# A change to a kernel

A Trainium2 kernel in raw Bass for eight cores. Each change is traced through the code before it is run; then its result is given, and at the end why.

## The inputs

From the reference program:

~~~python
kernel_name = 'mk_macaron_d2_jaxref_1024_60a23d'
~~~

The reference program's inputs, by name, type and shape, before any split over the cores:

~~~text
L0_attn_resid: float32 [8, 2048, 1024]
L0_attn_norm_w: float32 [1024]
L0_attn_skip_w: float32 [2048, 1024]
L0_attn_in_w: float32 [2048, 1024]
L0_attn_conv_w: float32 [2048, 4]
L0_attn_conv_b: float32 [2048]
L0_attn_wd1: float32 [64, 2048]
L0_attn_wd2: float32 [2048, 64]
L0_attn_wd2_b: float32 [2048]
L0_attn_wb: float32 [16, 2048]
L0_attn_wc: float32 [16, 2048]
L0_attn_A_log: float32 [2048, 16]
L0_attn_W_D: float32 [2048]
L0_attn_out_w: float32 [1024, 2048]
L0_ffn_w_freq_real: float32 [1024, 1024]
L0_ffn_w_freq_imag: float32 [1024, 1024]
L0_ffn_bias: float32 [1024]
L1_attn_w_qkv: float32 [1024, 3072]
L1_attn_b_qkv: float32 [3072]
L1_attn_w_proj: float32 [1024, 1024]
L1_attn_b_proj: float32 [1024]
L1_attn_bias_table: float32 [225, 16]
L1_ffn_W_r: float32 [1024, 1024]
L1_ffn_W_k: float32 [1024, 1024]
L1_ffn_W_v: float32 [1024, 1024]
L1_ffn_mu_r: float32 [1024]
L1_ffn_mu_k: float32 [1024]
~~~

## The kernel

This version passes the check below. Parts that the changes do not touch are left out, as marked.

~~~python
import collections
import contextlib
import numpy as np
import ml_dtypes
import concourse.bass as bass
import concourse.mybir as mybir
from concourse.bass_utils import run_bass_kernel_spmd
F32 = mybir.dt.float32
BF16 = mybir.dt.bfloat16
AF = mybir.ActivationFunctionType
ALU = mybir.AluOpType
AX = mybir.AxisListType
NPBF = ml_dtypes.bfloat16
D = 1024
T = 2048
E = 2048
NC = 8
EPS = 1e-5
CW = (416, 416, 416, 416, 384)
C0 = (0, 416, 832, 1248, 1664)
TBW = (104, 104, 104, 104, 96)
LO5 = (8, 0, 0, 0, 0)
W5 = (408, 416, 416, 416, 392)
W6 = (408, 416, 416, 416, 393)
NCH = 5
WMAX = 416
NSLOT = 7
Phase = collections.namedtuple("Phase", "kind c units o lo w sub")
def attn_blocks(c):
    return [(b * 104, min(104, W5[c] - b * 104)) for b in range(4)]
def list_phases():
    out = []
    count = collections.Counter()
    def add(kind, c, units, lo, width, sub=""):
        out.append(Phase(kind, c, units, count[kind], lo, width, sub))
        count[kind] += 1
    def front(c):
        n = CW[c]
        add("LD", c, 8, 0, n)
        add("NM", c, 8, 0, n, "plainF")
        add("FF", c, 16, 0, n, "F")
        add("NM", c, 9, 0, n, "rms")
        add("IN", c, 38, 0, n)
        add("BC", c, 3, 0, n)
        add("DL", c, 20, 0, n)
# ... lines 46 to 71 left out
PHASES, STAGES = list_phases()
S_TAIL = 10
S_TOK = 256 + S_TAIL
def unit_times(ph, u):
    k = ph.kind
    if k == "NM":
        return (1.0, 0.1) if u < 4 else (1.2, 1.2)
    if k == "RK":
        return (2.0, 0.0 if u < 16 else 1.55)
    return {"LD": (1.1, 0.0), "FF": (2.0, 0.35), "IN": (2.0, 2.2), "BC": (1.0, 0.0),
            "DL": (1.75, 1.15), "OU": (2.0, 0.3), "QK": (1.85, 0.0), "VV": (2.6, 0.0),
            "AT": (1.9, 1.0), "PJ": (2.0, 0.65)}[k]
def make_plan():
    plan = []
    for st, (i0, i1) in enumerate(STAGES):
        c = st - 1
        times = [unit_times(p, u) for p in PHASES[i0:i1] for u in range(p.units)]
        if not 0 <= c < NCH:
            plan += [(c, 0)] * len(times)
            continue
# ... lines 92 to 98 left out
        for x in want:
            run += x
            upto = min(S_TOK, int(round(run)))
            plan.append((c, upto - done))
            done = upto
        assert done == S_TOK
    return plan
PLAN = make_plan()
def build_program():
    nc = bass.Bass("TRN2", target_bir_lowering=False)
    def din(name, shape, dt=F32):
        return nc.dram_tensor(name, shape, dt, kind="ExternalInput").ap()
    def scratch(name, shape, dt):
        return nc.dram_tensor(name, shape, dt, kind="Internal").ap()
    x_in = din("x_in", [D, T])
    out_t = nc.dram_tensor("out", [D, T], F32, kind="ExternalOutput").ap()
    CC = din("CC", [D, D], BF16)
    SS = din("SS", [D, D], BF16)
# ... lines 117 to 119 left out
    W_ALL = din("W_ALL", [52, 128, 2048])
# ... lines 121 to 131 left out
    Q_OH = din("Q_OH", [225, 64], BF16)
    EW24 = din("EW24", [24, 104], BF16)
    BK16 = din("BK16", [16, 16, 104], BF16)
    IDN = din("IDN", [128, 128], BF16)
# ... lines 136 to 138 left out
    U_IN, U_OUT, U_RKV, U_QKV, U_PJ = 0, 16, 24, 36, 48
# ... lines 140 to 149 left out
    with contextlib.ExitStack() as st_:
        EE = st_.enter_context
        def sb(name, shape, dt=F32):
            return EE(nc.sbuf_tensor(name, shape, dt))
        def sem(name):
            return EE(nc.semaphore(name))
        AR_N = 26816
        arena = sb("arena", [128, AR_N])
        a_off = [0]
        def carve(words):
            a0 = a_off[0]
            a_off[0] += words
            assert a_off[0] <= AR_N, a_off
            return arena[:, a0:a0 + words]
# ... lines 164 to 174 left out
        f_Cb, f_Sb, f_Wr, f_Wi, f_P, f_Q = (
            arena[:, 4096 * k:4096 * k + 4096].bitcast(BF16) for k in range(6))
        xF = sb("xF", [128, 8, WMAX])
        xG = sb("xG", [128, 8, 420])
        bAB = sb("bAB", [128, 16, WMAX], BF16)
        bA, bB = bAB[:, 0:8, :], bAB[:, 8:16, :]
# ... lines 181 to 185 left out
        rb = xnb
        stg = sb("stg", [128, 4, 420])
        s1, s2, s3 = sb("s1", [128, 420]), sb("s2", [128, 420]), sb("s3", [128, 420])
        yraw = sb("yraw", [128, 2, WMAX], BF16)
        ones_k = sb("ones_k", [128, 128], BF16)
# ... lines 191 to 227 left out
        smx = sb("smx", [128, 2, 4])
        cast_buf = [dflat[:, 0:4096].bitcast(BF16).rearrange("p (u m) -> p u m", m=2048),
                    xG.rearrange("p c t -> p (c t)")[:, 0:3072].bitcast(BF16)
                    .rearrange("p (u m) -> p u m", m=2048),
                    bAB.rearrange("p c t -> p (c t)")[:, 0:6144]
                    .rearrange("p (u m) -> p u m", m=2048)]
        cin = [dtb[:, k, :] for k in (0, 1)]
        acc = [dtb[:, k, :] for k in (2, 3)]
        tcv = [dtb[:, k, :] for k in (4, 5)]
        tsk = [dtb[:, k, :] for k in (6, 7)]
        sgs = [dtb[:, 8, 208 * k:208 * k + 208].bitcast(BF16) for k in (0, 1)]
        est = [dtb[:, k, :] for k in (0, 1)]
        dls = [dtb[:, k, :] for k in (2, 3, 4, 5)]
        dxs = [dtb[:, 6, 208 * k:208 * k + 208].bitcast(BF16) for k in (0, 1)]
        dxt = [dtb[:, 7 + 2 * k, 0:256].bitcast(BF16) for k in (0, 1)]
        xls = [dtb[:, k, :] for k in (0, 1, 2, 3)]
        pex = [dtb[:, k, 0:416].rearrange("p (h t) -> p h t", h=4) for k in (0, 1)]
        pbf = [dtb[:, 2, 208 * k:208 * k + 208].bitcast(BF16).rearrange("p (h t) -> p h t", h=4)
               for k in (0, 1)]
        ptb = [dtb[:, 3, 208 * k:208 * k + 208].bitcast(BF16).rearrange("p (h t) -> p h t", h=4)
               for k in (0, 1)]
        bk = [EE(nc.psum_tensor(f"bk{i}", [128, 512], F32)) for i in range(3)]
        bs = [EE(nc.psum_tensor(f"bs{i}", [128, 512], F32)) for i in range(4)]
        by = EE(nc.psum_tensor("by", [128, 512], F32))
        i_c, i_g, i_v, i_a, i_p, i_q = (sem(n) for n in ("i_c", "i_g", "i_v", "i_a", "i_p", "i_q"))
        f_c, f_l, f_m, f_e, f_n, f_o, f_s = (
            sem(n) for n in ("f_c", "f_l", "f_m", "f_e", "f_n", "f_o", "f_s"))
        cl = [sem(f"cl{k}") for k in range(3)]
        cs = [sem(f"cs{k}") for k in range(3)]
        wl = [sem(f"wl{k}") for k in range(NSLOT)]
        x_up = sem("x_up")
        xf_l, xg_l, xf_s = sem("xf_l"), sem("xg_l"), sem("xf_s")
        o_s = sem("o_s")
        st_c = sem("st_c")
        st_p = sem("st_p")
        ln_s, ln_v, ln_l, ln_r, ln_d, ln_n = (
            sem(n) for n in ("ln_s", "ln_v", "ln_l", "ln_r", "ln_d", "ln_n"))
        rm_q, rm_l, rm_r, rm_x, rm_p = (sem(n) for n in ("rm_q", "rm_l", "rm_r", "rm_x", "rm_p"))
        mx_0, mx_d, mx_k, mx_z = sem("mx_0"), sem("mx_d"), sem("mx_k"), sem("mx_z")
        ff_p = sem("ff_p")
        ip_p, ip_s, sg_v, cv_v, cv_t, x1_v, d1_p = (
            sem(n) for n in ("ip_p", "ip_s", "sg_v", "cv_v", "cv_t", "x1_v", "d1_p"))
        ip_c, ip_h = sem("ip_c"), sem("ip_h")
        st_sg = [sem("st_sg0"), sem("st_sg1")]
        st_x1 = sem("st_x1")
        bc_e, bc_p, bc_b, bc_d, st_cc = (sem(n) for n in ("bc_e", "bc_p", "bc_b", "bc_d", "st_cc"))
        dl_p, dl_e, dl_l, dl_x, dl_t, dl_o = (
            sem(n) for n in ("dl_p", "dl_e", "dl_l", "dl_x", "dl_t", "dl_o"))
        st_dl = [sem(f"st_dl{k}") for k in range(4)]
        st_dx = [sem(f"st_dx{k}") for k in range(2)]
        ou_p = sem("ou_p")
        rk_p, rk_t, rk_k, rk_s, rk_v = (sem(n) for n in ("rk_p", "rk_t", "rk_k", "rk_s", "rk_v"))
        qk_p, qk_e, vv_p, vv_e = (sem(n) for n in ("qk_p", "qk_e", "vv_p", "vv_e"))
        at_s, at_m, at_e, at_u, at_r, at_w, at_t, at_c, at_o, at_y = (
            sem(n) for n in ("at_s", "at_m", "at_e", "at_u", "at_r", "at_w", "at_t", "at_c",
                             "at_o", "at_y"))
        pj_p = sem("pj_p")
        cy_v = sem("cy_v")
        s_l = [sem("s_l0"), sem("s_l1")]
        s_cr = sem("s_cr")
        s_b, s_e, s_h, s_hc, s_z, s_y, s_yr, s_g = (
            sem(n) for n in ("s_b", "s_e", "s_h", "s_hc", "s_z", "s_y", "s_yr", "s_g"))
        free_before = {}
        bank_of = {}
        freed = [None, None, None]
        def use_bank(key, b, by_sem, value):
            free_before[key] = freed[b]
            bank_of[key] = b
            freed[b] = (by_sem, value)
        units_of = []
        ring_at = {}
        def use_unit(key, src, by_sem, value, at):
            ring_at[key] = len(units_of)
            units_of.append((src, by_sem, value, at))
        up_base = {}
        n_up = n_nm = at_unit = 0
        for ph in PHASES:
            k, o = ph.kind, ph.o
            if k in ("FF", "OU", "PJ", "RK"):
                up_base[k, o] = n_up
                n_up += 8
            if k in ("LD", "FF", "OU", "PJ"):
                use_bank(("mean", n_nm), 2, ln_n, 8 * (n_nm + 1))
            if k == "NM":
                use_bank(("sq", o), 0, ln_n, 8 * (o + 1))
                n_nm += 1
            for m in range(16 if k in ("FF", "OU") else 0):
                if m < 8:
                    use_bank((k, o, m), (1, 0)[m % 2], x_up, up_base[k, o] + m + 1)
                    if k == "FF":
                        use_unit((k, o, m), ("M", m), ff_p, 8 * o + m + 1, at_unit + 2 * m + 1)
                    else:
                        use_unit((k, o, m), ("W", U_OUT + m), ou_p, 8 * o + m + 1,
                                 at_unit + 2 * m + 1)
            if k == "IN":
                use_bank(("d1", o), 2, bc_e, o + 1)
                for m in range(16):
                    use_bank((k, o, m, 0), 1, ip_c, 16 * o + m + 1)
                    use_bank((k, o, m, 1), 0, sg_v, 16 * o + m + 1)
                    use_unit((k, o, m), ("W", U_IN + m), ip_p, 32 * o + 2 * m + 2,
                             at_unit + 2 * m + 1)
            if k == "BC":
                use_bank((k, o), 1, bc_b, o + 1)
            if k == "DL":
                for m in range(16):
                    use_bank((k, o, m), (0, 1)[m % 2], dl_e, 16 * o + m + 1)
                    use_bank((k, o, m, "t"), 2, dl_o, 16 * o + m + 1)
            if k == "RK":
                for m in range(24):
                    if m == 16 and ph.sub == "a":
                        use_bank(("mean", n_nm), 2, ln_n, 8 * (n_nm + 1))
                    if m < 8:
                        use_bank((k, o, m), (1, 0, 2)[m % 3], rk_t, 8 * o + m + 1)
                    elif m < 16:
                        use_bank((k, o, m), (1, 0, 2)[m % 3], rk_k, 8 * o + m - 8 + 1)
                    else:
# ... lines 344 to 370 left out
        def wait_bank(e, key):
            if free_before[key] is not None:
                e.wait_ge(free_before[key][0], free_before[key][1])
            return bk[bank_of[key]]
        def wait_unit(e, key):
            u = ring_at[key]
            e.wait_ge(wl[u % NSLOT], 16 * (u // NSLOT + 1))
            return ring[u % NSLOT]
        def pe_mean(e, nm, m, width, go=None):
            if m == 0:
                wait_bank(e, ("mean", nm))
            e.wait_ge(st_c, 8 * nm + m + 1)
            e.matmul(out=bk[2][:, 0:width], lhsT=ones_k[:, :], rhs=bA[:, m, 0:width],
                     start=m == 0, stop=m == 7)
        def pe_load(e, ph, nm):
            for m in range(8):
                if m >= 3:
                    pe_mean(e, nm, m - 3, ph.w)
                yield
# ... lines 390 to 403 left out
        def pe_ffn(e, ph, nm):
            o, n = ph.o, ph.w
            for m in range(8):
                b = wait_bank(e, (ph.kind, o, m))
                wv = wait_unit(e, (ph.kind, o, m)).rearrange("p (h c m) -> p h c m", h=2, c=8)
                for hl in range(2):
                    for kc in range(8):
                        if m == 0 and hl == 0:
                            e.wait_ge(ln_n, 8 * (nm - 1) + kc + 1)
                        h = e.matmul(out=b[:, 0:n], lhsT=wv[:, hl, kc, :], rhs=bC[:, kc, 0:n],
                                     start=hl == 0 and kc == 0, stop=hl == 1 and kc == 7)
# ... lines 415 to 420 left out
        def pe_in(e, ph, nm):
            o, n = ph.o, ph.w
            for m in range(19):
                if m < 16:
                    wv = wait_unit(e, ("IN", o, m)).rearrange("p (h c m) -> p h c m", h=2, c=8)
                for hl in range(2):
                    if m < 16:
                        b = wait_bank(e, ("IN", o, m, 1 - hl))
                        for kc in range(8):
                            if m == 0 and hl == 0:
                                e.wait_ge(ln_n, 8 * (nm - 1) + kc + 1)
                            h = e.matmul(out=b[:, 0:n], lhsT=wv[:, 1 - hl, kc, :],
                                         rhs=bC[:, kc, 0:n], start=kc == 0, stop=kc == 7)
# ... lines 434 to 445 left out
        def pe_bc(e, ph):
            o, tb = ph.o, TBW[ph.c]
            yield
            e.wait_ge(bc_e, o + 1)
            b = wait_bank(e, ("BC", o)).bitcast(BF16)
            for k in range(4):
                h = e.transpose(out=b[0:tb, 96 * k:96 * k + 96], in_=dbc[:, tb * k:tb * k + tb],
                                identity=idn[0:96, 0:96])
            h.then_inc(bc_p, 1)
            yield
            yield
# ... lines 457 to 489 left out
        def pe_mix(e, ph, nm):
            o, n = ph.o, ph.w
            for m in range(24):
# ... lines 493 to 504 left out
                h.then_inc(rk_p, 1)
                if m >= 19 and ph.sub == "a":
                    pe_mean(e, nm, m - 19, W5[ph.c])
                yield
        def pe_qk(e, ph, nm):
            o, n = ph.o, ph.w
            for m in range(16):
                b = wait_bank(e, ("QK", o, m))
                wv = wait_unit(e, ("QK", o, m // 2)).rearrange("p (h c m) -> p h c m", h=2, c=8)
                for kc in range(8):
                    if m == 0:
                        e.wait_ge(ln_n, 8 * (nm - 1) + kc + 1)
                    h = e.matmul(out=b[:, 0:n], lhsT=wv[:, m % 2, kc, :], rhs=bC[:, kc, 0:n],
                                 start=kc == 0, stop=kc == 7)
                h.then_inc(qk_p, 1)
                yield
# ... lines 521 to 581 left out
        def pe_proj(e, ph, nm):
            o, n = ph.o, ph.w
            for m in range(8):
                b = wait_bank(e, ("PJ", o, m))
                wv = wait_unit(e, ("PJ", o, m // 2)).rearrange("p (h c m) -> p h c m", h=2, c=8)
                for kc in range(8):
                    h = e.matmul(out=b[:, 0:n], lhsT=wv[:, m % 2, kc, :], rhs=bC[:, kc, 0:n],
                                 start=kc == 0, stop=kc == 7)
                h.then_inc(pj_p, 1)
                if m >= 3:
                    pe_mean(e, nm, m - 3, W6[ph.c])
                yield
        def pe_layers(e):
            nm = 0
            for ph in PHASES:
                k = ph.kind
                if k == "LD":
                    yield from pe_load(e, ph, nm)
                if k == "NM":
                    yield from pe_norm(e, ph)
                    nm += 1
# ... lines 603 to 622 left out
        def pe_scan(e, c):
            n, tb = CW[c], TBW[c]
            for t in range(S_TOK):
# ... lines 626 to 649 left out
                                     start=(j + q) % 16 == 0, stop=(j + q) % 16 == 15)
                    h.then_inc(s_y, 1)
                yield
        def act_stat(e, x, nm, m, lo, width, sem_in, value):
            e.wait_ge(sem_in, value)
            e.copy(out=bA[:, m, 0:width], in_=x[:, m, lo:lo + width])
            e.activation(out=bB[:, m, 0:width], in_=x[:, m, lo:lo + width],
                         func=AF.Square).then_inc(st_c, 1)
        def wait_front_done(e, fronts):
            if fronts:
                e.wait_ge(dl_x, 16 * fronts)
                e.wait_ge(st_x1, 256 * fronts)
        def wait_front_stored(e, fronts):
            if fronts:
                for k in range(4):
                    e.wait_ge(st_dl[k], 64 * fronts)
                for k in range(2):
                    e.wait_ge(st_dx[k], 128 * fronts)
                    e.wait_ge(st_sg[k], 128 * fronts)
        def act_load(e, ph, nm, fronts):
            wait_front_done(e, fronts)
            for m in range(8):
                act_stat(e, xF, nm, m, 0, ph.w, xf_l, 16 * (ph.c + 1))
                yield
        def act_norm(e, ph, last_up):
            o, n = ph.o, ph.w
            if last_up is not None:
                act_stat(e, xF if ph.sub == "rms" else xG, o, 7, ph.lo, n, x_up, last_up)
            yield
            yield
            e.wait_ge(st_p, o + 1)
            e.activation(out=s1[:, 0:n], in_=bk[2][:, 0:n], func=AF.Square).then_inc(ln_s, 1)
            yield
            e.wait_ge(ln_v, o + 1)
            e.activation(out=s3[:, 0:n], in_=s2[:, 0:n], func=AF.Ln,
                         bias=csts[:, 0:1]).then_inc(ln_l, 1)
            e.wait_ge(ln_l, o + 1)
            e.activation(out=bk[0][:, 0:n], in_=s3[:, 0:n], func=AF.Exp,
                         scale=-0.5).then_inc(ln_r, 1)
            yield
            if ph.sub == "rms":
                e.wait_ge(rm_q, 2 * (ph.c + 1))
                e.activation(out=s3[:, 0:n], in_=s1[:, 0:n], func=AF.Ln,
                             bias=csts[:, 0:1]).then_inc(rm_l, 1)
                e.wait_ge(rm_l, ph.c + 1)
                e.activation(out=s3[:, 0:n], in_=s3[:, 0:n], func=AF.Exp,
                             scale=-0.5).then_inc(rm_r, 1)
            for _ in range(ph.units - 4):
                yield
        def act_resid16(e, ph, nm, x, lo, width, fronts):
            for u in range(16):
                if u == 2 and ph.kind == "OU":
                    wait_front_done(e, fronts)
                if u >= 2 and u % 2 == 0:
                    act_stat(e, x, nm, u // 2 - 1, lo, width, x_up,
                             up_base[ph.kind, ph.o] + u // 2)
                yield
        def act_in(e, ph, nm):
            o, n = ph.o, ph.w
            e.wait_ge(rm_p, 8 * (o + 1))
            e.wait_ge(ln_n, 8 * nm)
            for m in range(19):
                if m < 16:
                    b = bk[bank_of["IN", o, m, 1]]
                    e.wait_ge(ip_p, 32 * o + 2 * m + 1)
                    e.activation(out=tsk[m % 2][:, 0:n], in_=b[:, 0:n], func=AF.Tanh,
                                 scale=0.5).then_inc(ip_s, 1)
                if 1 <= m <= 16:
                    e.wait_ge(cv_v, 4 * (16 * o + m))
                    if m >= 3:
                        e.wait_ge(x1_v, 16 * o + m - 2)
                    e.activation(out=tcv[(m - 1) % 2][:, 0:n], in_=acc[(m - 1) % 2][:, 0:n],
                                 func=AF.Tanh).then_inc(cv_t, 1)
                yield
                if m < 16:
                    b = bk[bank_of["IN", o, m, 0]]
                    if m >= 2:
                        e.wait_ge(cv_v, 4 * (16 * o + m - 1))
                    e.copy(out=cin[m % 2][:, 0:3], in_=cvc[:, m, :]).then_inc(ip_h, 1)
                    e.wait_ge(ip_p, 32 * o + 2 * m + 2)
                    e.copy(out=cin[m % 2][:, 3:3 + n], in_=b[:, 0:n])
                    e.wait_ge(ip_h, 16 * o + m + 1)
                    e.copy(out=cvc[:, m, :], in_=b[:, n - 3:n]).then_inc(ip_c, 1)
                yield
        def act_bc(e, ph):
            o, tb = ph.o, TBW[ph.c]
            e.wait_ge(d1_p, o + 1)
            if o:
                e.wait_ge(st_cc, 16 * o)
            e.copy(out=dbc[:, 0:ph.w], in_=bk[2][0:96, 0:ph.w]).then_inc(bc_e, 1)
            yield
            e.wait_ge(bc_p, o + 1)
            b = bk[bank_of["BC", o]].bitcast(BF16)
            e.copy(out=btT[ph.c % 2][0:tb, :, :],
                   in_=b[0:tb, 0:384].rearrange("p (k j) -> p k j", k=4)).then_inc(bc_b, 1)
            yield
            yield
        def act_delta(e, ph):
            o, n, tb = ph.o, ph.w, TBW[ph.c]
            for u in range(20):
# ... lines 750 to 762 left out
                if 0 <= j < 16:
                    b = bk[2].bitcast(BF16)
                    e.wait_ge(dl_t, 16 * o + j + 1)
                    if 8 * o + j // 2:
                        e.wait_ge(st_dx[j % 2], 16 * (8 * o + j // 2))
                    e.copy(out=dxt[j % 2][0:tb, :], in_=b[0:tb, 0:512]).then_inc(dl_o, 1)
                yield
        def act_mix(e, ph, nm):
            o, n = ph.o, ph.w
            for m in range(24):
# ... lines 773 to 775 left out
                if m < 8:
                    e.activation(out=rb[:, m, 0:n], in_=b[:, 0:n], func=AF.Tanh,
                                 scale=0.5).then_inc(rk_t, 1)
                elif m < 16:
                    if m >= 10:
                        e.wait_ge(rk_s, 8 * o + m - 9)
                    e.activation(out=stg[:, 2 + m % 2, 0:n], in_=b[:, 0:n],
                                 func=AF.Relu).then_inc(rk_k, 1)
                if 9 <= m <= 16:
                    e.wait_ge(rk_k, 8 * o + m - 8)
                    e.activation(out=bC[:, m - 9, 0:n], in_=stg[:, 2 + (m - 1) % 2, 0:n],
                                 func=AF.Square).then_inc(rk_s, 1)
                if m >= 17 and ph.sub == "a":
                    act_stat(e, xG, nm, m - 17, LO5[ph.c], W5[ph.c], x_up,
                             up_base["RK", o] + m - 16)
                yield
        def act_qk(e, ph):
            o, n = ph.o, ph.w
            for m in range(16):
                b = bk[bank_of["QK", o, m]]
                e.wait_ge(qk_p, 16 * o + m + 1)
                if m < 8:
                    e.activation(out=bA[:, m, 0:n], in_=b[:, 0:n], func=AF.Identity,
                                 scale=csts[:, 1:2], bias=qb[:, m:m + 1]).then_inc(qk_e, 1)
                else:
                    e.activation(out=bB[:, m - 8, 0:n], in_=b[:, 0:n], func=AF.Identity,
                                 bias=qb[:, m:m + 1]).then_inc(qk_e, 1)
                yield
        def act_vv(e, ph):
            o = ph.o
            blocks = attn_blocks(ph.c)
            for m in range(8):
# ... lines 808 to 810 left out
                for k in range(2):
                    t0, nb = blocks[2 * (m % 2) + k]
                    h = e.copy(out=bD[0:nb, 2 * (m % 2) + k, 256 * vu:256 * vu + 256],
                               in_=b[0:nb, 256 * k:256 * k + 256])
                h.then_inc(vv_e, 1)
                yield
        def act_att(e, ph):
# ... lines 818 to 820 left out
            for u in range(36):
                g = u // 2 - 2
                if g >= 0 and u % 2 == 1:
                    t0, nb = blocks[g // 4]
                    hp, h0 = 64 * (g % 2), 4 * (g % 4 // 2)
                    e.wait_ge(at_o, 16 * o + g + 1)
                    e.copy(out=bC[hp:hp + 64, h0:h0 + 4, t0:t0 + nb],
                           in_=bk[1][hp:hp + 64, 0:416].rearrange("p (h t) -> p h t", h=4)
                           [:, :, 0:nb]).then_inc(at_y, 1)
                if g >= 0 and u % 2 == 0:
                    t0, nb = blocks[g // 4]
                    e.wait_ge(at_t, 16 * o + g + 1)
                    e.copy(out=ptb[g % 2][0:nb, :, 0:nb],
                           in_=tpb[0:nb, 0:416].rearrange("p (h t) -> p h t", h=4)
                           [:, :, 0:nb]).then_inc(at_c, 1)
# ... lines 836 to 848 left out
        def act_proj(e, ph, nm):
            for m in range(8):
                if m >= 1:
                    act_stat(e, xG, nm, m - 1, LO5[ph.c], W6[ph.c], x_up,
                             up_base["PJ", ph.o] + m)
                yield
        def act_layers(e):
            nm = fronts = 0
            last_up = None
            for ph in PHASES:
                k = ph.kind
                if k == "LD":
                    yield from act_load(e, ph, nm, fronts)
                    last_up = None
                if k == "NM":
                    yield from act_norm(e, ph, last_up)
                    nm += 1
                if k == "FF":
                    yield from act_resid16(e, ph, nm, xF if ph.sub == "F" else xG, ph.lo, ph.w,
                                           fronts)
                if k == "OU":
                    yield from act_resid16(e, ph, nm, xG, ph.lo, ph.w, fronts)
                if k == "IN":
                    yield from act_in(e, ph, nm)
# ... lines 873 to 896 left out
                        e.wait_ge(s_l[r], 64 * ((16 * c + ET) // 2 + 1))
                    if k >= 4:
                        e.wait_ge(s_h, k - 3)
                    e.activation(out=abar[:, k % 4, 0:n], in_=rec_dl[r][:, 0:n], func=AF.Exp,
                                 scale=Aneg[:, ET, t % 16:t % 16 + 1]).then_inc(s_e, 1)
                yield
        def dve_norm(e, ph, fronts):
            o, n, lo = ph.o, ph.w, ph.lo
            x = xF if ph.sub in ("plainF", "rms") else xG
            mix, rms = ph.sub in ("mixa", "mixb"), ph.sub == "rms"
            second = ph.sub == "mixb"
            mo = 2 * ph.c + second
            if mix or rms:
                wait_front_stored(e, fronts)
            if mix and second and ph.c == 0:
                e.wait_ge(x_up, up_base["PJ", 0] + 8)
                e.tensor_copy(out=x4[:, :, :], in_=xG[:, :, 8:9])
            yield
            if mix:
                if ph.c == 0:
                    e.memset(xnb[:, :, 0:1], 0.0).then_inc(mx_0, 1)
                else:
                    e.tensor_copy(out=xnb[:, :, 0:1],
                                  in_=(pv_b if second else pv_a)[:, :, :]).then_inc(mx_0, 1)
            yield
            e.wait_ge(st_p, o + 1)
            e.wait_ge(ln_s, o + 1)
            e.tensor_tensor(out=s2[:, 0:n], in0=bk[0][:, 0:n], in1=s1[:, 0:n],
                            op=ALU.subtract).then_inc(ln_v, 1)
            yield
            yield
            e.wait_ge(ln_r, o + 1)
            if rms:
                e.tensor_tensor(out=s1[:, 0:n], in0=s2[:, 0:n], in1=bk[0][:, 0:n],
                                op=ALU.mult).then_inc(rm_q, 1)
                e.wait_ge(rm_q, 2 * ph.c + 1)
                e.tensor_tensor(out=s1[:, 0:n], in0=s1[:, 0:n], in1=bk[0][:, 0:n],
                                op=ALU.mult).then_inc(rm_q, 1)
            for i in range(11):
                if i < 8:
                    if i >= 2:
                        e.wait_ge(rm_x if rms else ln_n, 8 * (ph.c if rms else o) + i - 1)
                    e.tensor_tensor(out=stg[:, i % 2, 0:n], in0=x[:, i, lo:lo + n],
                                    in1=bk[2][:, 0:n], op=ALU.subtract).then_inc(ln_d, 1)
                j = i - 1
                if 0 <= j < 8:
                    e.wait_ge(ln_d, 8 * o + j + 1)
                    if rms:
                        if j >= 4:
                            e.wait_ge(rm_p, 8 * ph.c + j - 3)
                        e.tensor_tensor(out=xls[j % 4][:, 0:n], in0=stg[:, j % 2, 0:n],
                                        in1=bk[0][:, 0:n], op=ALU.mult).then_inc(rm_x, 1)
                    else:
                        dst = xnb[:, j, 1:1 + n] if mix else bC[:, j, 0:n]
                        e.tensor_tensor(out=dst, in0=stg[:, j % 2, 0:n], in1=bk[0][:, 0:n],
                                        op=ALU.mult).then_inc(ln_n, 1)
                j = i - 2
                if rms and 0 <= j < 8:
                    if j == 0:
                        e.wait_ge(rm_r, ph.c + 1)
                    e.wait_ge(rm_x, 8 * ph.c + j + 1)
                    e.scalar_tensor_tensor(out=bC[:, j, 0:n], in0=xls[j % 4][:, 0:n],
                                           scalar=nwc[:, j:j + 1], in1=s3[:, 0:n],
                                           op0=ALU.mult, op1=ALU.mult).then_inc(ln_n, 1)
                if mix and 0 <= j < 8:
                    if j == 0:
                        e.wait_ge(mx_0, mo + 1)
                    e.wait_ge(ln_n, 8 * o + j + 1)
                    if j >= 2:
                        e.wait_ge(mx_k, 8 * mo + j - 1)
                    e.tensor_tensor(out=stg[:, 2 + j % 2, 0:n], in0=xnb[:, j, 1:1 + n],
                                    in1=xnb[:, j, 0:n], op=ALU.subtract).then_inc(mx_d, 1)
                if mix and i == 9:
                    e.tensor_copy(out=(pv_b if second else pv_a)[:, :, :], in_=xnb[:, :, n:n + 1])
                j = i - 3
                if mix and 0 <= j < 8:
                    e.wait_ge(mx_d, 8 * mo + j + 1)
                    e.scalar_tensor_tensor(out=bA[:, j, 0:n], in0=stg[:, 2 + j % 2, 0:n],
                                           scalar=murc[:, j:j + 1], in1=xnb[:, j, 0:n],
                                           op0=ALU.mult, op1=ALU.add)
                    e.scalar_tensor_tensor(out=bB[:, j, 0:n], in0=stg[:, 2 + j % 2, 0:n],
                                           scalar=mukc[:, j:j + 1], in1=xnb[:, j, 0:n],
                                           op0=ALU.mult, op1=ALU.add).then_inc(mx_k, 1)
                if i in (1, 3, 5) or (rms and i == 7):
                    yield
            if mix and second and ph.c == 4:
# ... lines 983 to 988 left out
        def dve_ffn(e, ph):
            o, n, lo = ph.o, ph.w, ph.lo
            x = xF if ph.sub == "F" else xG
            for m in range(8):
                yield
                e.wait_ge(ff_p, 8 * o + m + 1)
                e.scalar_tensor_tensor(out=x[:, m, lo:lo + n],
                                       in0=bk[bank_of["FF", o, m]][:, 0:n],
                                       scalar=fbias[:, m:m + 1], in1=x[:, m, lo:lo + n],
                                       op0=ALU.add, op1=ALU.add).then_inc(x_up, 1)
                yield
# ... lines 1000 to 1029 left out
        def dve_delta(e, ph):
            o, n = ph.o, ph.w
            for u in range(20):
                j = u - 1
                if 0 <= j < 16:
                    e.wait_ge(dl_l, 16 * o + j + 1)
                    if j >= 2:
                        e.wait_ge(dl_t, 16 * o + j - 1)
                    e.tensor_tensor(out=dxs[j % 2][:, 0:n], in0=dls[j % 4][:, 0:n],
                                    in1=bAB[:, j, 0:n], op=ALU.mult).then_inc(dl_x, 1)
                yield
        def dve_out(e, ph):
            o, n, lo = ph.o, ph.w, ph.lo
            for m in range(8):
                if m == 0:
                    e.wait_ge(xg_l, 16 * (ph.c + 1))
                    if ph.c:
                        e.tensor_copy(out=xG[:, :, 0:4], in_=xcar[:, :, :])
                    if ph.c == 4:
                        e.tensor_copy(out=xG[:, :, 388:392], in_=x03[:, :, :])
                        e.tensor_copy(out=xG[:, :, 392:393], in_=x4[:, :, :])
                yield
                e.wait_ge(ou_p, 8 * o + m + 1)
                e.tensor_tensor(out=xG[:, m, lo:lo + n], in0=bk[bank_of["OU", o, m]][:, 0:n],
                                in1=xG[:, m, lo:lo + n], op=ALU.add).then_inc(x_up, 1)
                yield
        def dve_mix(e, ph):
            o, n, lo = ph.o, ph.w, ph.lo
            for m in range(24):
                if m >= 16:
                    e.wait_ge(rk_p, 24 * o + m + 1)
                    e.scalar_tensor_tensor(out=stg[:, m % 2, 0:n], in0=rb[:, m - 16, 0:n],
                                           scalar=1.0, in1=bk[bank_of["RK", o, m]][:, 0:n],
                                           op0=ALU.add, op1=ALU.mult).then_inc(rk_v, 1)
                    e.wait_ge(rk_v, 8 * o + m - 15)
                    e.scalar_tensor_tensor(out=xG[:, m - 16, lo:lo + n], in0=stg[:, m % 2, 0:n],
                                           scalar=0.25, in1=xG[:, m - 16, lo:lo + n],
                                           op0=ALU.mult, op1=ALU.add).then_inc(x_up, 1)
                if m == 23 and ph.sub == "a" and ph.c == 0:
                    e.wait_ge(x_up, up_base["RK", o] + 8)
                    e.tensor_copy(out=x03[:, :, :], in_=xG[:, :, 4:8])
                if m == 23 and ph.sub == "b" and ph.c < 4:
                    e.tensor_copy(out=xcar[:, :, :], in_=xG[:, :, 416:420]).then_inc(cy_v, 1)
                yield
        def dve_att(e, ph):
# ... lines 1075 to 1101 left out
        def dve_proj(e, ph):
            o, n, lo = ph.o, ph.w, ph.lo
            for m in range(8):
                e.wait_ge(pj_p, 8 * o + m + 1)
                e.scalar_tensor_tensor(out=xG[:, m, lo:lo + n],
                                       in0=bk[bank_of["PJ", o, m]][:, 0:n],
                                       scalar=pbias[:, m:m + 1], in1=xG[:, m, lo:lo + n],
                                       op0=ALU.add, op1=ALU.add).then_inc(x_up, 1)
                yield
        def idle(ph):
            for _ in range(ph.units):
                yield
        def dve_layers(e):
            fronts = 0
            for ph in PHASES:
                k = ph.kind
                if k in ("LD", "BC", "QK", "VV"):
                    yield from idle(ph)
                if k == "NM":
                    yield from dve_norm(e, ph, fronts)
                if k == "FF":
# ... lines 1123 to 1133 left out
                    yield from dve_att(e, ph)
                if k == "PJ":
                    yield from dve_proj(e, ph)
        def dve_scan(e, c):
            n = CW[c]
            for t in range(S_TOK):
                j = t - 3
                if 0 <= j < 256:
                    k, ET = 256 * c + j, j // 16
                    if j == 0 and c:
                        e.wait_ge(s_hc, 128 * c)
                    e.wait_ge(s_e, k + 1)
                    e.wait_ge(s_b, k // 2 + 1)
                    if k >= 6:
                        e.wait_ge(s_z, (k - 6) // 2 + 1)
                    e.tensor_tensor_scan(out=hring[:, k % 6, 0:n], data0=abar[:, k % 4, 0:n],
                                         data1=bs[k % 4][:, 0:n],
                                         initial=hcar[:, ET, j % 16:j % 16 + 1], op0=ALU.mult,
                                         op1=ALU.add).then_inc(s_h, 1)
                if t >= 23 and t % 16 == 7:
                    ET = t // 16 - 1
                    u = 16 * c + ET
                    e.wait_ge(s_y, 8 * (u + 1))
                    if u >= 2:
                        e.wait_ge(s_g, u - 1)
                    e.scalar_tensor_tensor(out=yraw[:, u % 2, 0:n], in0=rec_xs[u % 2][:, 0, 0:n],
                                           scalar=WDh[:, ET:ET + 1], in1=by[:, 0:n],
                                           op0=ALU.mult, op1=ALU.add).then_inc(s_yr, 1)
                yield
        def pool_layers(e):
            for ph in PHASES:
                if ph.kind == "NM" and ph.sub == "rms":
                    for u in range(9):
                        if u >= 5:
                            for j in (2 * (u - 5), 2 * (u - 5) + 1):
                                e.wait_ge(rm_x, 8 * ph.c + j + 1)
                                e.tensor_tensor(out=xF[:, j, 0:ph.w], in0=xF[:, j, 0:ph.w],
                                                in1=xls[j % 4][:, 0:ph.w],
                                                op=ALU.add).then_inc(rm_p, 1)
                        yield
                elif ph.kind == "BC":
                    tb = TBW[ph.c]
                    yield
                    yield
                    e.wait_ge(bc_b, ph.o + 1)
                    for k in range(4):
                        e.tensor_tensor(out=diagb[ph.c % 2][0:tb, :, tb * k:tb * k + tb],
                                        in0=idn[0:tb, 0:tb].unsqueeze(1).broadcast_to((tb, 16, tb)),
                                        in1=btT[ph.c % 2][0:tb, k, 64:80].unsqueeze(2)
                                        .broadcast_to((tb, 16, tb)),
                                        op=ALU.mult).then_inc(bc_d, 1)
                    yield
                else:
                    yield from idle(ph)
        def pool_scan(e, c):
            n = CW[c]
            for t in range(S_TOK):
                if t >= 24 and t % 16 == 8:
                    u = 16 * c + t // 16 - 1
                    e.wait_ge(s_yr, u + 1)
                    if u >= 18:
                        e.wait_ge(ou_p, 8 * ((u - 18) // 16 + 1))
                    e.tensor_tensor(out=ygr[:, u % 18, 0:n], in0=yraw[:, u % 2, 0:n],
                                    in1=rec_xs[u % 2][:, 1, 0:n], op=ALU.mult).then_inc(s_g, 1)
                j = t - 6
                if j >= 0 and j % 2 == 0 and j < 256:
                    k, ET = 256 * c + j, j // 16
                    if j == 0:
                        e.wait_ge(s_cr, 16 * (c + 1))
                    e.wait_ge(s_h, k + 2)
                    e.tensor_copy(out=hcar[:, ET, j % 16:j % 16 + 2],
                                  in_=hring[:, k % 6:k % 6 + 2, n - 1]).then_inc(s_hc, 1)
                    if k >= 4:
                        e.wait_ge(s_y, (k - 4) // 2 + 1)
                    e.tensor_tensor(out=zring[:, k % 4:k % 4 + 2, 0:n],
                                    in0=hring[:, k % 6:k % 6 + 2, 0:n],
                                    in1=crep[:, j % 16:j % 16 + 2, 0:n],
                                    op=ALU.mult).then_inc(s_z, 1)
                yield
        def sp_weights(e, step, at):
            while at < len(units_of):
                if at >= NSLOT:
# ... lines 1216 to 1218 left out
                    e.wait_ge(by_sem, value)
                kind, k = units_of[at][0]
                if kind == "M":
                    src = scr_M[k].rearrange("p h m -> p (h m)")
                else:
# ... lines 1224 to 1227 left out
        def sp_load_back(e, c):
            e.wait_ge(xf_s, 16 * (c + 1))
            if c:
                e.wait_ge(o_s, 32 * c)
                e.wait_ge(cy_v, c)
            e.dma_start(out=xG[:, :, 4:4 + CW[c]], in_=scr_x[c][:, :, 0:CW[c]]).then_inc(xg_l, 16)
        def sp_layers(e):
            for ph in PHASES:
                k, c, o, n = ph.kind, ph.c, ph.o, ph.w
                if k == "LD":
                    for u in range(8):
                        if u == 4 and c >= 1:
                            sp_load_back(e, c - 1)
                        yield
                elif k == "OU" and c == 4:
                    sp_load_back(e, 4)
                    yield from idle(ph)
                elif k == "IN":
                    e.wait_ge(rm_p, 8 * (c + 1))
                    e.dma_start(out=scr_x[c][:, :, 0:n], in_=xF[:, :, 0:n]).then_inc(xf_s, 16)
                    for u in range(38):
                        m = u // 2
# ... lines 1250 to 1258 left out
                        yield
                elif k == "BC":
                    yield
                    e.wait_ge(bc_e, o + 1)
                    e.dma_start(out=scr_c[c, :, 0:n], in_=dbc[80:96, 0:n]).then_inc(st_cc, 16)
                    yield
                    yield
                elif k == "DL":
                    for u in range(20):
                        j = u - 1
# ... lines 1269 to 1277 left out
                        if u == 19 and c < 4:
                            e.wait_ge(xf_s, 16 * (c + 1))
                            e.dma_start(out=xF[:, :, 0:CW[c + 1]],
                                        in_=x_in3[:, :, C0[c + 1]:C0[c + 1] + CW[c + 1]]
                                        ).then_inc(xf_l, 16)
                        yield
                elif k == "RK" and ph.sub == "b":
                    for u in range(24):
                        if u in (21, 23):
# ... lines 1287 to 1289 left out
                            if c == 0:
                                e.dma_start(out=out3[:, cs, 5:412], in_=xG[:, cs, 9:416]).then_inc(o_s, 16)
                            elif c < 4:
                                t0 = C0[c] - 4
                                e.dma_start(out=out3[:, cs, t0:t0 + 416],
                                            in_=xG[:, cs, 0:416]).then_inc(o_s, 16)
                            else:
                                e.dma_start(out=out3[:, cs, 1660:2048],
                                            in_=xG[:, cs, 0:388]).then_inc(o_s, 16)
                        yield
                    if c == 4:
                        e.dma_start(out=out3[:, :, 0:5], in_=xG[:, :, 388:393],
                                    allow_slow_non_contiguous=True).then_inc(o_s, 16)
                        e.wait_ge(o_s, 16 * 11)
                else:
                    yield from idle(ph)
        def sp_record(e, c, ET):
            u, n, tb = 16 * c + ET, CW[c], TBW[c]
            q = u % 2
            if u >= 2:
                e.wait_ge(s_g, u - 1)
            e.dma_start(out=rec_dx[q][0:tb, :], in_=scr_dx[c, ET, 0:tb, :]).then_inc(s_l[q], 16)
            e.dma_start(out=rec_dl[q][:, 0:n], in_=scr_dl[c, ET, :, 0:n]).then_inc(s_l[q], 16)
            e.dma_start(out=rec_xs[q][:, 0, 0:n], in_=scr_x1[c, ET, :, 0:n]).then_inc(s_l[q], 16)
            e.dma_start(out=rec_xs[q][:, 1, 0:n], in_=scr_sg[c, ET, :, 0:n]).then_inc(s_l[q], 16)
# ... lines 1315 to 1332 left out
        def barrier(e, me, k):
            e.drain().then_inc(bar[me], 1)
            for other in ("sp", "pool", "act", "dve", "pe"):
                if other != me:
                    e.wait_ge(bar[other], k)
        def sp_init(e):
# ... lines 1339 to 1359 left out
            for dst, src in cst:
                e.dma_start(out=dst, in_=src, allow_slow_non_contiguous=True).then_inc(i_c, 16)
            e.dma_start(out=xF[:, :, 0:CW[0]], in_=x_in3[:, :, 0:CW[0]]).then_inc(xf_l, 16)
            e.wait_ge(i_a, 2)
            e.dma_start(out=scr_sm[:, :], in_=bias8[:, :]).then_inc(i_q, 16)
# ... lines 1365 to 1379 left out
        I_C = 16 * 18
# ... lines 1381 to 1403 left out
        def dve_init(e):
# ... lines 1405 to 1428 left out
            for k in range(16):
                e.wait_ge(f_e, 32 + k + 1)
                oc, dh = k // 2, k % 2
                e.scalar_tensor_tensor(
# ... lines 1433 to 1435 left out
                    in1=f_Mh.rearrange("p (k m) -> p k m", k=8)[:, 4 * dh:4 * dh + 4,
                                                                128 * oc:128 * oc + 128],
                    op0=ALU.mult, op1=ALU.subtract).then_inc(f_o, 1)
        def act_init(e):
            e.wait_ge(i_c, I_C)
            e.activation(out=Aneg[:, :, :], in_=Aneg[:, :, :], func=AF.Exp)
            e.copy(out=bt_a[:, 0, :], in_=bt_f[:, 0, :])
            e.copy(out=bt_a[0:97, 1, :], in_=bt_f[0:97, 1, :]).then_inc(i_a, 1)
            e.wait_ge(i_p, 1)
            e.copy(out=bias8[:, :], in_=bk[0][0:64, 0:16]).then_inc(i_a, 1)
            for g in range(48):
                st, k = g // 16, g % 16
# ... lines 1448 to 1553 left out
        def _(e):
            pe_init(e)
            barrier(e, "pe", 1)
            layers, scan = pe_layers(e), None
            for step, (c, tokens) in enumerate(PLAN):
                next(layers)
                if step == 0 or PLAN[step - 1][0] != c:
                    scan = pe_scan(e, c) if 0 <= c < NCH else None
                for _ in range(tokens):
                    next(scan)
    return nc
def host_prep(inputs):
# ... lines 1566 to 1570 left out
    WS = 8
# ... lines 1572 to 1579 left out
    OH = np.zeros((225, 64), NPBF)
# ... lines 1581 to 1583 left out
    EW = np.zeros((24, 104), NPBF)
# ... lines 1585 to 1587 left out
    BK = np.full((16, 16, 104), -32768.0, NPBF)
    for x in range(13):
        BK[x, :, x * 8:x * 8 + 8] = 0.0
    def get(name):
        return np.asarray(inputs[name], f32)
    def rows_of(w, parts):
        k, m = w.shape
        u = w.reshape(k // 128, 128, m // (128 * parts), parts, 128).transpose(2, 1, 3, 0, 4)
        return u.reshape(u.shape[0], 128, parts * k)
# ... lines 1597 to 1627 left out
def kernel(**inputs):
    in_maps = host_prep(inputs)
    nc = build_program()
    res = run_bass_kernel_spmd(nc, in_maps, core_ids=list(range(NC)))
    outs = [np.ascontiguousarray(np.asarray(r["out"]).T) for r in res.results]
    return np.stack(outs, axis=0)
~~~

## The check

Each version is built for the chip and then run in the instruction-level simulator with its race detector on. The run must end, and the outputs must be finite and agree with the reference within bounds. A version can fail by a data race, a semaphore race, a deadlock, NaN or inf, wrong values, a read of memory that it has not written, or a refusal by the build. The simulator fills memory that was never written with NaN and refuses most reads of bytes that still belong to an earlier tile. The race detector takes semaphore waits and drains, with what follows from them, as order. Queue order serves between TensorE's matmuls and transposes, except in the row-tile case below; on another engine it does not order a compute instruction's write after an earlier compute instruction's read, whatever the distance. It also counts as data races, when nothing orders them, two engines on one PSUM bank and 32-partition quadrant, reads included; two matmuls from different row tiles of one tiling mode into one bank and quadrant; and two Pool instructions in which different Q7 cores both read or both write the same 16 partitions, the cores being counted from each operand's start partition. A wait on an engine's compute instruction covers its earlier compute instructions. Most reads of SBUF or PSUM bytes last written under another tensor's name are refused, padding included.

## Change 1, to the kernel above

~~~diff
--- before.py
+++ after.py
@@ -264,6 +264,7 @@
             sem(n) for n in ("ln_s", "ln_v", "ln_l", "ln_r", "ln_d", "ln_n"))
         rm_q, rm_l, rm_r, rm_x, rm_p = (sem(n) for n in ("rm_q", "rm_l", "rm_r", "rm_x", "rm_p"))
         mx_0, mx_d, mx_k, mx_z = sem("mx_0"), sem("mx_d"), sem("mx_k"), sem("mx_z")
+        ln_m, ln_e = sem("ln_m"), sem("ln_e")
         ff_p = sem("ff_p")
         ip_p, ip_s, sg_v, cv_v, cv_t, x1_v, d1_p = (
             sem(n) for n in ("ip_p", "ip_s", "sg_v", "cv_v", "cv_t", "x1_v", "d1_p"))
@@ -300,6 +301,11 @@
             ring_at[key] = len(units_of)
             units_of.append((src, by_sem, value, at))
         up_base = {}
+        d_ahead, e_ahead = [0], [0]
+        for ph in PHASES:
+            if ph.kind == "NM":
+                d_ahead.append(d_ahead[-1] + (8 if ph.sub == "rms" else 4))
+                e_ahead.append(e_ahead[-1] + (0 if ph.sub == "rms" else 4))
         n_up = n_nm = at_unit = 0
         for ph in PHASES:
             k, o = ph.kind, ph.o
@@ -686,6 +692,9 @@
             e.wait_ge(ln_l, o + 1)
             e.activation(out=bk[0][:, 0:n], in_=s3[:, 0:n], func=AF.Exp,
                          scale=-0.5).then_inc(ln_r, 1)
+            if ph.sub != "rms":
+                e.wait_ge(ln_r, o + 1)
+                e.copy(out=s3[:, 0:n], in_=bk[2][:, 0:n]).then_inc(ln_m, 1)
             yield
             if ph.sub == "rms":
                 e.wait_ge(rm_q, 2 * (ph.c + 1))
@@ -933,14 +942,21 @@
                 e.tensor_tensor(out=s1[:, 0:n], in0=s1[:, 0:n], in1=bk[0][:, 0:n],
                                 op=ALU.mult).then_inc(rm_q, 1)
             for i in range(11):
-                if i < 8:
+                if i < 8 and (rms or i % 2 == 0):
+                    if i == 0 and not rms:
+                        e.wait_ge(ln_m, e_ahead[o] // 4 + 1)
                     if i >= 2:
                         e.wait_ge(rm_x if rms else ln_n, 8 * (ph.c if rms else o) + i - 1)
                     e.tensor_tensor(out=stg[:, i % 2, 0:n], in0=x[:, i, lo:lo + n],
                                     in1=bk[2][:, 0:n], op=ALU.subtract).then_inc(ln_d, 1)
                 j = i - 1
                 if 0 <= j < 8:
-                    e.wait_ge(ln_d, 8 * o + j + 1)
+                    if rms:
+                        e.wait_ge(ln_d, d_ahead[o] + j + 1)
+                    elif j % 2 == 0:
+                        e.wait_ge(ln_d, d_ahead[o] + j // 2 + 1)
+                    else:
+                        e.wait_ge(ln_e, e_ahead[o] + j // 2 + 1)
                     if rms:
                         if j >= 4:
                             e.wait_ge(rm_p, 8 * ph.c + j - 3)
@@ -1170,6 +1186,19 @@
                                 e.tensor_tensor(out=xF[:, j, 0:ph.w], in0=xF[:, j, 0:ph.w],
                                                 in1=xls[j % 4][:, 0:ph.w],
                                                 op=ALU.add).then_inc(rm_p, 1)
+                        yield
+                elif ph.kind == "NM":
+                    o, n, lo = ph.o, ph.w, ph.lo
+                    x = xF if ph.sub == "plainF" else xG
+                    for u in range(8):
+                        i = 2 * u - 7
+                        if i > 0:
+                            if i == 1:
+                                e.wait_ge(ln_m, e_ahead[o] // 4 + 1)
+                            else:
+                                e.wait_ge(ln_n, 8 * o + i - 1)
+                            e.tensor_tensor(out=stg[:, 1, 0:n], in0=x[:, i, lo:lo + n],
+                                            in1=s3[:, 0:n], op=ALU.subtract).then_inc(ln_e, 1)
                         yield
                 elif ph.kind == "BC":
                     tb = TBW[ph.c]
~~~

### Trace

1. The diff, hunk by hunk.
- Semaphores `ln_m` and `ln_e` are added.
- Host lists `d_ahead` and `e_ahead` hold running counts per NM phase: 8 and 0 for rms, 4 and 4 otherwise.
- `act_norm`, non-rms: a wait on `ln_r`, then a copy of `bk[2]` into `s3`, incrementing `ln_m`.
- `dve_norm`: a non-rms norm subtracts only even i, into `stg[:, 0]`. i=0 waits `ln_m`. The multiply waits on `ln_d` or `ln_e` with new values.
- `pool_layers`: non-rms NM does i = 1, 3, 5, 7 from `x` and `s3` into `stg[:, 1]`, incrementing `ln_e`. The rms branch keeps its yield.

2. Semaphores and space. The printed names, with `cl`, `cs`, `wl` and the five barriers counted singly, come to about 116. Two more stay far under the 256 that the Trainium skill's overview states. No SBUF or PSUM is added.

3. Counts. Does `ln_d` still match?
- The first norm of a front is plainF, o=0: `d_ahead[0]`=0, and DVE increments at i=0, 2, 4, 6. j=0 waits 1, j=2 waits 2, j=6 waits 4.
- The rms norm o=1: `d_ahead[1]`=4, eight increments, j=0 waits 5 and j=7 waits 12.
- A following norm o=2 starts at 12 if it is non-rms: j=6 waits 16.
- `ln_e`: o=0 gives waits 1 to 4 for j=1, 3, 5, 7. o=1 adds nothing, and o=2 begins at `e_ahead[2]`=4, so waits 5 to 8.
- `ln_m`: `e_ahead[o] // 4 + 1` is 1 for o=0 and 2 for o=2, one ACT increment per non-rms norm.
The lists are built in PHASES order, and `ph.o` is the running count of NM, so the index is right. Each semaphore has one incrementing engine in the printed code, and every target is exact.

4. ACT copy, `e.copy(out=s3[:, 0:n], in_=bk[2][:, 0:n])`. Does it overwrite `s3` while the Exp still reads it? `e.wait_ge(ln_r, o + 1)` is the Exp's own completion, so it does not. Does Pool in an earlier norm still read `s3` when this norm's Ln writes it? Ln waits `ln_v` o+1, a DVE instruction that follows the earlier norm's j=7 multiply, itself behind that norm's fourth `ln_e`. Pool's reads are therefore finished. An rms norm's DVE read of `s3` is likewise an earlier DVE instruction covered by the next `ln_v`.

5. PSUM banks. ACT reads `bk[2]`; can DVE read it at once? The first DVE read of `bk[2]` in a non-rms norm is the i=0 subtract, after `e.wait_ge(ln_m, e_ahead[o] // 4 + 1)`. The earlier DVE subtract reads `bk[0]` and ends before `ln_v`. Multiplies read `bk[0]` after the Exp has ended. Can TensorE reuse `bk[2]` too early? The mean's bank is freed at `ln_n` 8*(n_nm+1), whose last increment lies after both the copy and i=6. GpSimd touches only `x`, `s3` and `stg`, all SBUF, as the skill's PSUM page demands. No pair of engines meets on the bank.

6. `stg[:, 1]`, now written by Pool.
- i=1 waits only `ln_m`. Who read the slot last? An earlier DVE multiply or `dve_mix` read. `ln_m` follows ACT's wait on `ln_v` o+1, and that wait covers every earlier DVE instruction. `act_mix` uses slots 2 and 3 only.
- i=3 waits `ln_n` 8o+2, which is j=1's multiply, the reader of the slot. i=5 waits 8o+4 (j=3), i=7 waits 8o+6 (j=5).
- On DVE, j=1 waits the first `ln_e`, j=7 the fourth, so each read follows its write.
- `stg[:, 0]`: i=2 waits 8o+1 (j=0), i=4 waits 8o+3 (j=2), i=6 waits 8o+5.
- Later DVE writers, such as rms i=1 and `dve_mix`, run after a DVE wait on `ln_e`, so Pool's write precedes them.
All orders on the slot have a wait behind them.

7. Pool's reads of `x`. For plainF, `xF` came by DMA; `act_load` waited `xf_l` before its statistics, and `ln_m` is later on ACT. For residual updates, DVE's `x_up` writes precede its `ln_v` instruction, which `ln_m` covers. Can a later write overtake the Pool read? FF writes `xF` on DVE after it passed the last `ln_e`. Pool's rms adds into `xF` wait `rm_x`, a DVE increment made after DVE passed plainF's last `ln_e`; that wait orders them against Pool's own earlier reads without relying on queue order. DMA reloads come later, behind `rm_p` and `xf_s`, or `cy_v` for `xG`. Nothing is left open.

8. Deadlock, with one layer unit per step before its scan tokens.
- ACT reaches the copy in unit 3, after `ln_v` from DVE unit 2.
- DVE unit 4 does i=0, 1; unit 5 i=2, 3; unit 6 i=4, 5; unit 7 the rest.
- Pool's `i = 2 * u - 7` gives 1, 3, 5, 7 at u=4 to 7.
- DVE unit 5, j=1, needs Pool unit 4, which needs ACT unit 3. Pool unit 5, i=3, needs j=1 of DVE unit 5. DVE unit 6, j=3, needs Pool unit 5.
- In the last unit, Pool i=7 needs j=5 at DVE i=6, and DVE needs Pool's i=7 only at i=8.
Could scan tokens close a cycle? Pool token t needs `s_h` for j=t-5, which DVE issues at its token t-2, and `s_yr` issued at t-1. Thus Pool's tokens before step u need only DVE tokens before step u. The chain never goes forward in step, and where it stays within one step it goes back to an earlier instruction.

9. Units. Pool always yields eight times in this branch. `dve_norm` prints four yields plus three for non-rms, and one more may lie in the left-out lines; plainF is printed as 8 units. The units of mix norms are in left-out lines of `list_phases`, so they cannot be confirmed, but `dve_norm` has the same fixed shape for all non-rms kinds.

10. Values and legality. All operands are fp32, start at partition 0 and have equal width n, at most 416 against 420 columns. `s3` is written by ACT under that name for the same width. The copy carries the same mean, so subtraction gives the same quantity. Each GpSimd core writes and reads its own partitions. The DVE and GpSimd port lock costs time only.

11. Weighing: no printed order is missing. The riskiest new access is Pool's i=1 write of `stg[:, 1]`, closed by `e.wait_ge(ln_m, e_ahead[o] // 4 + 1)` through ACT's wait on `ln_v`. The remaining doubt is hidden uses of `s3` or `stg` and hidden unit counts. A pass is the forecast.

Verdict before the run: it passes the check (chance of passing: 87 in 100).

### Result

The version passed the check. It also gave the right result on a Trainium2 chip.

## Why change 1 passed

A near version failed with a data race:

~~~text
PsumBankConflict: PSUM bank conflict (core 0): DVE READ(bk2) and the earlier Activation READ(bk2) both use PSUM bank 2, partitions 0-31, and nothing orders them: the earlier instruction is Activation instruction #72 and engine DVE is only synchronized with Activation instructions through #71.
Prior Instruction I-5345 : ACT TensorCopy out=[dt.float32@s3_set:[[420, 128], [1, 416]]] in=[dt.float32@bk2_set:[[512, 128], [1, 416]]]  update:S[ln_m]++1
Current Instruction I-12198 : DVE TensorTensor out=[dt.float32@stg_set:[[1680, 128], [1, 416]]] in=[dt.float32@xF_set:[[3328, 128], [1, 416]], dt.float32@bk2_set:[[512, 128], [1, 416]]] op=AluOpType.subtract  update:S[ln_d]++1
~~~

From that version to this one:

~~~diff
--- before.py
+++ after.py
@@ -944,4 +944,6 @@
             for i in range(11):
                 if i < 8 and (rms or i % 2 == 0):
+                    if i == 0 and not rms:
+                        e.wait_ge(ln_m, e_ahead[o] // 4 + 1)
                     if i >= 2:
                         e.wait_ge(rm_x if rms else ln_n, 8 * (ph.c if rms else o) + i - 1)
~~~

The place where this could most easily have broken is PSUM bank 2. The change makes ACT read the mean a second time, `e.copy(out=s3[:, 0:n], in_=bk[2][:, 0:n]).then_inc(ln_m, 1)`, while DVE is about to read the same bank in its i=0 subtract. DVE's older wait, `e.wait_ge(ln_r, o + 1)`, covers ACT only through the Exp, the instruction just before the copy.

The line that closes the gap is `e.wait_ge(ln_m, e_ahead[o] // 4 + 1)` under `if i == 0 and not rms:`. The near version differs only by its absence, and its message fits: the ACT copy into `s3` is instruction #72, DVE is synchronized through #71, and the DVE subtract from `xF` and `bk2` into `stg` is the unordered partner.

The deciding rule is stated by the check and the skill's PSUM page: two engines on one bank and quadrant collide, reads included. The page measured ScalarE-read with VectorE-read raising the error.

Pool's half holds through the `ln_m` wait before i=1, the `ln_n` waits before i=3, 5 and 7, and DVE's `ln_e` waits before each odd multiply.

The trace in hindsight. The forecast was right. Step 5 decided it: it asked whether DVE could read `bk[2]` during the ACT copy and closed that with the `ln_m` wait, the very line the near version lacks. Recounts agree: `ln_d` 1 to 4, then 5 to 12, then 13 to 16; `ln_e` 1 to 4 and 5 to 8; Pool's i = 1, 3, 5, 7 at u = 4 to 7. Step 8 is too narrow where it says that Pool's tokens need only DVE tokens: `pool_scan` also waits on `s_y`, `s_cr` and `ou_p`, which the step does not trace; the run ended without a deadlock all the same. Step 10's 420 columns hold for `stg`, `s3` and `xG`, but `xF` has only 416, which the width of at most 416 still fits. Step 9 rested partly on left-out lines, the units of mix norms in `list_phases`, and the doubt in step 11 concerned hidden uses of `s3` and `stg`; the pass settles both for this check. The chip run gave the right result as well.

To carry over. When a change adds a second PSUM read on one engine after the instruction whose semaphore the other engine waits on, check that the other engine's next access to that bank waits for the new read, even if both only read.
